# A change to a kernel

A Trainium2 kernel in raw Bass. Each change is traced through the code before it is run; then its result is given, and at the end why.

## The inputs

The reference program's inputs, by name, type and shape:

~~~text
x: float32 [8, 128, 256]
ctx_2048: float32 [8, 128, 256]
g_xattn: float32 [1]
g_ffn: float32 [1]
L0_xattn_ssm_kernel: float32 [16, 256]
L0_xattn_D: float32 [16]
L0_ffn_w_gate_up: float32 [2048, 256]
L0_ffn_w_proj: float32 [256, 1024]
~~~

## The kernel

This version passes the check below. Parts that the changes do not touch are left out, as marked.

~~~python
from contextlib import ExitStack
import concourse.bass as bass
from concourse import mybir
ALU = mybir.AluOpType
ACT = mybir.ActivationFunctionType
AX = mybir.AxisListType
F32 = mybir.dt.float32
F16 = mybir.dt.float16
BF16 = mybir.dt.bfloat16
RMAX = bass.bass_isa.ReduceOp.max
P = 128
B, D_MODEL, L = 8, 128, 256
H, HD = 16, 8
HID = 1024
LN_EPS = 1e-5
RMS_EPS = 2.0 ** -23
NB = 4
LB = L // P
UNITS = H * LB * NB
HU = LB * NB
WRAP = 12
PAIRS = 36
ROWS_A, ROWS_B = 5, 3
WIDE = 16
HG = 4
MB = HID // P
W_ORDER = (0, 2, 1, 3)
R = HID // P
GROUP = 64
CW = 512
CHUNKS = 2 * HID // CW
TOK = NB * P
def flamingo_layer(nc, x, ctx_in, g_xattn, g_ffn, w_turned, d_skip, w_gu, w_proj, out):
    ctx = ExitStack()
    with ctx:
        def sb(name, shape, dt):
            return ctx.enter_context(nc.sbuf_tensor(name, shape, dt))
        def sem(name):
            return ctx.enter_context(nc.semaphore(name))
        def view(buf, offset, *dims):
            row = 1
            for n in buf.shape[1:]:
                row *= n
            return bass.AP(tensor=buf, offset=offset, ap=[[row, P], *[list(d) for d in dims]])
# ... lines 45 to 48 left out
        toep = sb("toep", [P, H, L], F32)
        k_t = [sb(f"k_t{i}", [P, UNITS * WRAP], F32) for i in range(2)]
        q_t = [sb(f"q_t{i}", [P, UNITS * WRAP], F32) for i in range(2)]
        kv = [sb(f"kv{i}", [P, UNITS * PAIRS], F32) for i in range(2)]
        prod_a = sb("prod_a", [P, HU, ROWS_A, H * HD], F32)
        prod_b = sb("prod_b", [P, 2 * HG * HU * ROWS_B * WIDE], F32)
        fold_b = sb("fold_b", [P, HG * HU * WIDE], F32)
        sum_b = sb("sum_b", [P, HU, H * HD], F32)
# ... lines 57 to 62 left out
        w_scale = sb("w_scale", [P, CHUNKS, LB * CW], BF16)
        w_half = sb("w_half", [P, LB * CW], BF16)
        w_val = sb("w_val", [P, LB * CW], BF16)
        wp_abs = sb("wp_abs", [P, R, L], BF16)
        wp_sgn = sb("wp_sgn", [P, R, L], BF16)
        wp_scale = sb("wp_scale", [P, L], BF16)
# ... lines 69 to 71 left out
        anti = sb("anti", [P, P], F32)
        ones_col = sb("ones_col", [P, 2], F32)
        ones64 = sb("ones64", [P, P], BF16)
        ones8 = sb("ones8", [P, P], BF16)
        pick = sb("pick", [P, 2], BF16)
        d_row = sb("d_row", [P, H], F32)
# ... lines 78 to 83 left out
        minus_half = sb("minus_half", [P, NB], F32)
        s_max = sb("s_max", [P, 4], F32)
        h_scale = sb("h_scale", [P, 4], F32)
        ms = sb("ms", [P, 2 * NB], F32)
        ms_r = sb("ms_r", [P, 2 * NB], F32)
        coef = sb("coef", [P, 2 * NB], F32)
        h_val = sb("h_val", [P, 2, TOK], F32)
        d_eye = kv[1][:, 0:HG * P].rearrange("p (h m) -> p h m", h=HG)
        xt = [k_t[i][:, 0:1024].bitcast(F16).rearrange("p (s d t) -> p s d t", s=2, d=LB) for i in range(2)]
        h_hi = kv[0][:, 0:2048].bitcast(F16).rearrange("p (m t) -> p m t", m=MB)
        h_lo = kv[0][:, 2048:4096].bitcast(F16).rearrange("p (m t) -> p m t", m=MB)
        silu = w_nat[:, 0].rearrange("p r l -> p (r l)").bitcast(F32).rearrange("p (n t) -> p n t", n=2)
        h_sq = w_nat[:, 1].rearrange("p r l -> p (r l)").bitcast(F32).rearrange("p (n t) -> p n t", n=2)
        h_acc = wp_nat[:, 0, :].bitcast(F32)
        ps = ctx.enter_context(nc.psum_tensor("ps", [P, 8, 512], F32))
        TP, YB, GU = 0, 2, 4
        ld_ctx = [sem(f"ld_ctx{i}") for i in range(2)]
        ld_x = [sem(f"ld_x{i}") for i in range(2)]
        ld_t = [sem(f"ld_t{g}") for g in range(H // HG)]
        ld_small = sem("ld_small")
        ld_w = [sem(f"ld_w{n}") for n in range(3)]
        ident_ready = sem("ident_ready")
        consts_ready = sem("consts_ready")
        sel_ready = sem("sel_ready")
        b_zeroed = sem("b_zeroed")
        pool_step = sem("pool_step")
        dve_step = sem("dve_step")
        diag_ready = sem("diag_ready")
        var_ready = sem("var_ready")
        rstd_ready = sem("rstd_ready")
        norm_ready = sem("norm_ready")
        tp_written = sem("tp_written")
        tp_read = sem("tp_read")
        k_ready = [sem(f"k_ready{i}") for i in range(2)]
        q_ready = [sem(f"q_ready{i}") for i in range(2)]
        kv_ready = [sem(f"kv_ready{i}") for i in range(2)]
        y_ready = sem("y_ready")
        y_used = sem("y_used")
        sumb_ready = sem("sumb_ready")
        sum_ready = sem("sum_ready")
        scale_ready = sem("scale_ready")
        clip_ready = sem("clip_ready")
        wq_ready = sem("wq_ready")
        wpq_ready = sem("wpq_ready")
        smax_psum = sem("smax_psum")
        smax_col = sem("smax_col")
# ... lines 130 to 132 left out
        red_ready = sem("red_ready")
# ... lines 134 to 140 left out
        h_ready = sem("h_ready")
# ... lines 142 to 151 left out
        USE_K = (0, 6)
        USE_Q = (2, 8)
        USE_W = {0: 4, 2: 5, 1: 10, 3: 11}
        USE_WP = 12
        N_USES = USE_WP + 2
        ADDS = MB - 1
        def pair_products(eng, i, g):
            n = HG * HU
            k0, o0 = g * n * WRAP, g * n * PAIRS
            eng.tensor_tensor(view(kv[i], o0, (PAIRS, n), (HD, 4), (1, HD)),
                              view(k_t[i], k0, (WRAP, n), (0, 4), (1, HD)),
                              view(k_t[i], k0, (WRAP, n), (1, 4), (1, HD)), ALU.mult)
            eng.tensor_tensor(view(kv[i], o0 + 4 * HD, (PAIRS, n), (1, 4)),
                              view(k_t[i], k0, (WRAP, n), (1, 4)),
                              view(k_t[i], k0 + 4, (WRAP, n), (1, 4)), ALU.mult).then_inc(kv_ready[i], 1)
        def turned_x(i, part, n):
            return xt[i][:, part, :, 2 * P * n:2 * P * (n + 1)].rearrange("p d (b t) -> p b d t", b=2)
        def low_part(eng, i, m):
            n = MB * i + m
            eng.wait_ge(hhi_ready, n + 1)
            eng.tensor_tensor(h_lo[:, m, :], h_val[:, n % 2, :], h_hi[:, m, :], ALU.subtract)\
               .then_inc(hlo_ready[i], 1)
        block = ctx.enter_context(nc.Block())
        @block.sync
        def _(sp):
            def halves(t, i):
                return t[NB * i:NB * (i + 1)].rearrange("b p l -> p b l")
            def load_toeplitz(g):
                src = bass.AP(tensor=w_turned.tensor, offset=HG * g * (P + L), ap=[[1, P], [P + L, HG], [1, L]])
                sp.dma_start(toep[:, HG * g:HG * (g + 1), :], src).then_inc(ld_t[g], 16)
            sp.dma_start(c_nat[:, 0:NB, :], halves(ctx_in, 0)).then_inc(ld_ctx[0], 16)
            sp.dma_start(x_nat[:, 0:NB, :], halves(x, 0)).then_inc(ld_x[0], 16)
            load_toeplitz(0)
            load_toeplitz(1)
            load_toeplitz(2)
            load_toeplitz(3)
            sp.dma_start(c_nat[:, NB:B, :], halves(ctx_in, 1)).then_inc(ld_ctx[1], 16)
            sp.dma_start(x_nat[:, NB:B, :], halves(x, 1)).then_inc(ld_x[1], 16)
            for tb in range(B):
                sp.wait_ge(y_out, tb + 1)
                sp.dma_start(out[tb], x1[:, tb, :]).then_inc(stored, 16)
            sp.wait_ge(stored, 16 * B)
        @block.gpsimd
        def _(pool):
            steps = [0]
            def link(ins):
                steps[0] += 1
                ins.then_inc(pool_step, 1)
                pool.wait_ge(pool_step, steps[0])
            def inv_sqrt(k, n):
                pool.wait_ge(var_ready, n + 1)
                c = k if isinstance(k, slice) else slice(NB * k, NB * (k + 1))
                nc.gpsimd.tensor_tensor(rstd[:, c], var_eps[:, c], minus_half[:, 0:c.stop - c.start], ALU.pow)\
                    .then_inc(rstd_ready, 1)
            def diagonal(g):
                if g == 0:
                    pool.wait_ge(ld_small, 48)
                eye = view(anti, 0, (0, HG), (1, P))
                if g >= 1:
                    pool.wait_ge(diag_ready, g)
                link(nc.gpsimd.tensor_tensor(d_eye, eye, view(d_row, HG * g, (1, HG), (0, P)), ALU.mult))
                pool.wait_ge(ld_t[g], 16)
                t = toep[:, HG * g:HG * (g + 1), P:2 * P]
                nc.gpsimd.tensor_tensor(t, t, d_eye, ALU.add).then_inc(diag_ready, 1)
            def sum_rows_b(i, g):
                n = H // HG * i + g
                pool.wait_ge(y_used, HG * (n + 1))
                if i == 1 and g == 0:
                    pool.wait_ge(red_ready, NB)
                units = HG * HU
                row = [view(prod_b, n % 2 * units * ROWS_B * WIDE + r * WIDE, (ROWS_B * WIDE, units), (1, HD + 3))
                       for r in range(ROWS_B)]
                if n >= 1:
                    pool.wait_ge(sumb_ready, n)
                total = view(fold_b, 0, (WIDE, units), (1, HD + 3))
                link(nc.gpsimd.tensor_tensor(total, row[0], row[1], ALU.add))
                link(nc.gpsimd.tensor_tensor(total, total, row[2], ALU.add))
                nc.gpsimd.tensor_tensor(view(sum_b, HG * HD * g, (HD, HG), (H * HD, HU), (1, HD)),
                                        view(fold_b, 0, (HU * WIDE, HG), (WIDE, HU), (1, HD)),
                                        view(fold_b, HD, (HU * WIDE, HG), (WIDE, HU), (1, HD)),
                                        ALU.add).then_inc(sumb_ready, 1)
            def add_squares(i, m):
                n = MB * i + m
                pool.wait_ge(hsq_ready, n + 1)
                if i == 1 and m == 1:
                    pool.wait_ge(ssq_ready, 1)
                if m >= 2:
                    pool.wait_ge(hacc_ready, ADDS * i + m - 1)
                first = h_sq[:, 0, :] if m == 1 else h_acc
                nc.gpsimd.tensor_tensor(h_acc, first, h_sq[:, m % 2, :], ALU.add).then_inc(hacc_ready, 1)
            def coefs(i):
                pool.wait_ge(ms_ready, i + 1)
                if i == 0:
                    pool.wait_ge(tanh_ready, 1)
                c = slice(NB * i, NB * (i + 1))
                link(nc.gpsimd.tensor_tensor(ms_r[:, c], ms[:, c], minus_half[:], ALU.pow))
                nc.gpsimd.tensor_tensor(coef[:, c], ms_r[:, c], view(g_tanh, 1, (0, NB)), ALU.mult)\
                    .then_inc(coef_ready, 1)
            link(nc.gpsimd.memset(ident[:], 0.0))
            nc.gpsimd.affine_select(out=ident[:], in_=ident[:], compare_op=ALU.not_equal, fill=1.0, base=0,
                                    pattern=[[-1, P]], channel_multiplier=1).then_inc(ident_ready, 1)
            link(nc.gpsimd.memset(anti[:], 0.0))
            link(nc.gpsimd.affine_select(out=anti[:], in_=anti[:], compare_op=ALU.not_equal, fill=1.0, base=1 - P,
                                         pattern=[[1, P]], channel_multiplier=1))
            link(nc.gpsimd.memset(minus_half[:], -0.5))
            inv_sqrt(0, 0)
            diagonal(0)
            nc.gpsimd.memset(ones_col[:], 1.0)
            for n in range(2):
                pool.dma_start(w_nat[:, n, :, :], w_gu[HID * n:HID * (n + 1)].rearrange("(p r) l -> p r l", r=R))\
                    .then_inc(ld_w[n], 16)
            pool.dma_start(wp_nat[:], w_proj.rearrange("(t p) n -> p t n", p=P)).then_inc(ld_w[2], 16)
            nc.gpsimd.memset(fold_b[:], 0.0)
            nc.gpsimd.memset(prod_b[:], 0.0).then_inc(b_zeroed, 1)
            diagonal(1)
            diagonal(2)
            diagonal(3)
            link(nc.gpsimd.memset(ones8[:], 1.0))
            per = GROUP // R
            link(nc.gpsimd.affine_select(out=ones8[:], in_=ones8[:], compare_op=ALU.is_ge, fill=0.0, base=0,
                                         pattern=[[-per, P // per], [0, per]], channel_multiplier=1))
            nc.gpsimd.affine_select(out=ones8[:], in_=ones8[:], compare_op=ALU.is_ge, fill=0.0, base=per - 1,
                                    pattern=[[per, P // per], [0, per]],
                                    channel_multiplier=-1).then_inc(consts_ready, 1)
            inv_sqrt(1, 1)
            sum_rows_b(0, 0)
            pool.wait_ge(diag_ready, H // HG)
            pool.wait_ge(k_ready[1], 1)
            pair_products(nc.gpsimd, 1, 0)
            sum_rows_b(0, 1)
            pair_products(nc.gpsimd, 1, 1)
            sum_rows_b(0, 2)
            pair_products(nc.gpsimd, 1, 2)
            sum_rows_b(0, 3)
            pool.wait_ge(smax_col, 1)
            nc.gpsimd.partition_all_reduce(s_max[:, 1:2], s_max[:, 0:1], P, RMAX).then_inc(smax_all, 1)
            inv_sqrt(slice(2 * NB, 2 * NB + 2), 2)
            inv_sqrt(slice(2 * NB + 2, 3 * NB), 3)
            pair_products(nc.gpsimd, 1, 3)
            for m in range(MB):
                low_part(pool, 0, m)
                if m >= 1:
                    add_squares(0, m)
                if m % 2 == 1:
                    sum_rows_b(1, m // 2)
            inv_sqrt(slice(3 * NB, 3 * NB + 2), 4)
            inv_sqrt(slice(3 * NB + 2, 4 * NB), 5)
            coefs(0)
            for m in range(1, MB):
                add_squares(1, m)
            coefs(1)
        @block.scalar
        def _(act):
            act.dma_start(d_row[:], bass.AP(tensor=d_skip.tensor, offset=0, ap=[[0, P], [1, H]])).then_inc(ld_small, 16)
            for n, g in enumerate((g_xattn, g_ffn)):
                act.dma_start(g_raw[:, n:n + 1], bass.AP(tensor=g.tensor, offset=0, ap=[[0, P], [1, 1]]))\
                   .then_inc(ld_small, 16)
            act.wait_ge(ld_small, 48)
            nc.scalar.activation(g_tanh[:], g_raw[:], ACT.Tanh).then_inc(tanh_ready, 1)
            steps = [0]
            def evac_heads(dst, use, ready):
                for n in range(2):
                    act.wait_ge(tp_written, use + n + 1)
                    for lb in range(LB):
                        ins = nc.scalar.copy(
                            view(dst, lb * NB * WRAP + 2 * n * WRAP, (WRAP, 2), (HU * WRAP, H), (1, HD)),
                            view(ps, (TP + n) * 512 + lb * 256, (P, 2), (HD, H), (1, HD)))
                    ins.then_inc(tp_read, 1)
                act.wait_ge(tp_read, use + 2)
                nc.scalar.copy(view(dst, HD, (WRAP, UNITS), (1, 4)),
                               view(dst, 0, (WRAP, UNITS), (1, 4))).then_inc(ready, 1)
            def evac_w(use, a, s):
                act.wait_ge(tp_written, use + 1)
                bank = ps[:, TP + use % 2, :].bitcast(BF16)
                nc.scalar.activation(a, bank, ACT.Abs)
                nc.scalar.activation(s, bank, ACT.Sign).then_inc(tp_read, 1)
            def evac_scale(k):
                act.wait_ge(sum_ready, k + 1)
                bank = GU + 2 * (k % 2)
                nc.scalar.mul(w_scale[:, W_ORDER[k], :], view(ps, bank * 512, (1, LB * CW)), 1.0 / GROUP)\
                    .then_inc(scale_ready, 1)
            evac_heads(k_t[0], USE_K[0], k_ready[0])
            evac_heads(q_t[0], USE_Q[0], q_ready[0])
# ... lines 335 to 342 left out
            evac_scale(2)
            evac_scale(3)
            for n in range(2):
                r = slice(n * R // 2, (n + 1) * R // 2)
                evac_w(USE_WP + n, wp_abs[:, r, :], wp_sgn[:, r, :])
            act.wait_ge(sum_ready, CHUNKS + 1)
            nc.scalar.mul(wp_scale[:], ps[:, GU, 0:L], 1.0 / GROUP).then_inc(scale_ready, 1)
            def x_high(i):
                for n in range(2):
                    act.wait_ge(xt_psum, 2 * i + n + 1)
                    nc.scalar.copy(turned_x(i, 0, n), view(ps, (TP + n) * 512, (256, 2), (P, LB), (1, P)))\
                       .then_inc(xhi_ready, 1)
            def gate_silu(i, m):
                n = MB * i + m
                act.wait_ge(gate_ready, n + 1)
                if n >= 2:
                    act.wait_ge(h_ready, n - 1)
                nc.scalar.activation(silu[:, n % 2, :], ps[:, GU + 2 * (n % 2), :], ACT.Silu).then_inc(silu_ready, 1)
            def parts_of_h(i, m):
                n = MB * i + m
                act.wait_ge(h_ready, n + 1)
                if i == 1 and m == 0:
                    act.wait_ge(o_ready, NB)
                nc.scalar.copy(h_hi[:, m, :], h_val[:, n % 2, :]).then_inc(hhi_ready, 1)
                if m >= 2:
                    act.wait_ge(hacc_ready, ADDS * i + max(1, m - 2))
                elif i == 1:
                    act.wait_ge(hacc_ready, ADDS)
                nc.scalar.square(h_sq[:, m % 2, :], h_val[:, n % 2, :]).then_inc(hsq_ready, 1)
# ... lines 372 to 379 left out
        def _(dve):
            steps = [0]
            def link(ins):
                steps[0] += 1
                ins.then_inc(dve_step, 1)
                dve.wait_ge(dve_step, steps[0])
            def norm_stats(src, k, i, bs):
                for b in bs:
                    last = nc.vector.bn_stats(stats[:, NB * k + b, :], src[:, NB * i + b, :])
                link(last)
                for b in bs:
                    last = nc.vector.bn_aggr(mv[:, NB * k + b, :], stats[:, NB * k + b, :])
                link(last)
                c = slice(NB * k + bs[0], NB * k + bs[-1] + 1)
                nc.vector.tensor_scalar(var_eps[:, c], mv[:, c, 1], LN_EPS, None, ALU.add).then_inc(var_ready, 1)
            def normalise(src, k, i, bs, turned):
                for b in bs:
                    o = (NB * i + b) * L
                    dst = view(n_nat, o + P - 1, (P, LB), (-1, P)) if turned else view(n_nat, o, (P, LB), (1, P))
                    nc.vector.tensor_scalar(dst, view(src, o, (P, LB), (1, P)), mv[:, NB * k + b, 0:1],
                                            rstd[:, NB * k + b:NB * k + b + 1],
                                            ALU.subtract, ALU.mult).then_inc(norm_ready, 1)
            def products(i, h):
                n = H * i + h
                dve.wait_ge(y_ready, n + 1)
                y0, q0 = (YB + n % 2) * 512, h * HU * WRAP
                a0, b0 = h * HD, h % (2 * HG) * HU * ROWS_B * WIDE
                if n >= 2 * HG and h % HG == 0:
                    dve.wait_ge(sumb_ready, n // HG - 1)
                if n == H:
                    dve.wait_ge(red_ready, NB)
                nc.vector.tensor_tensor(view(prod_a, a0, (ROWS_A * P, HU), (P, 4), (1, HD)),
                                        view(ps, y0, (PAIRS, HU), (HD, 4), (1, HD)),
                                        view(q_t[i], q0, (WRAP, HU), (1, 4), (1, HD)), ALU.mult)
                nc.vector.tensor_tensor(view(prod_a, a0 + 4 * P, (ROWS_A * P, HU), (4, 2), (1, 4)),
                                        view(ps, y0 + 4 * HD, (PAIRS, HU), (0, 2), (1, 4)),
                                        view(q_t[i], q0 + 4, (WRAP, HU), (4, 2), (1, 4)), ALU.mult)
                nc.vector.tensor_tensor(view(prod_b, b0 + 1, (ROWS_B * WIDE, HU), (WIDE + 1, ROWS_B), (1, HD)),
                                        view(ps, y0 + HD, (PAIRS, HU), (HD, ROWS_B), (1, HD)),
                                        view(q_t[i], q0, (WRAP, HU), (0, ROWS_B), (1, HD)),
                                        ALU.mult).then_inc(y_used, 1)
            def clip(k):
                s = w_scale[:, W_ORDER[k], :]
                dve.wait_ge(scale_ready, k + 1)
                nc.vector.tensor_scalar(s, s, 1e-8, None, ALU.max).then_inc(clip_ready, 1)
            def ternary(a, sgn, s, half, val, dst, done):
                nc.vector.tensor_scalar(half, s, 0.5, None, ALU.mult)
                link(nc.vector.tensor_tensor(val, s, a, ALU.subtract))
                link(nc.vector.tensor_tensor(val, a, val, ALU.add))
                link(nc.vector.tensor_tensor(a, a, half, ALU.is_gt))
                link(nc.vector.tensor_tensor(val, val, a, ALU.mult))
                nc.vector.tensor_tensor(dst, val, sgn, ALU.mult).then_inc(done, 1)
            def quantise(k):
                c = W_ORDER[k]
                dve.wait_ge(clip_ready, k + 1)
                dve.wait_ge(wq_ready, k) if k else None
                dst = wq[:, :, CW * c:CW * (c + 1)]
                pair = lambda t: t.rearrange("p (d j) -> p d j", d=LB)
                ternary(*(pair(t) for t in (w_abs[:, c, :], w_sgn[:, c, :], w_scale[:, c, :], w_half[:], w_val[:])),
                        dst, wq_ready)
            def quantise_projection():
                dve.wait_ge(scale_ready, CHUNKS + 1)
                link(nc.vector.tensor_scalar(wp_scale[:], wp_scale[:], 1e-8, None, ALU.max))
                link(nc.vector.tensor_scalar(wp_half[:], wp_scale[:], 0.5, None, ALU.mult))
                s, half = view(wp_scale, 0, (0, R), (1, L)), view(wp_half, 0, (0, R), (1, L))
                link(nc.vector.tensor_tensor(wpq[:], s, wp_abs[:], ALU.subtract))
                link(nc.vector.tensor_tensor(wpq[:], wp_abs[:], wpq[:], ALU.add))
                link(nc.vector.tensor_tensor(wp_abs[:], wp_abs[:], half, ALU.is_gt))
                link(nc.vector.tensor_tensor(wpq[:], wpq[:], wp_abs[:], ALU.mult))
                nc.vector.tensor_tensor(wpq[:], wpq[:], wp_sgn[:], ALU.mult).then_inc(wpq_ready, 1)
            def hidden_scale():
                dve.wait_ge(smax_psum, 1)
                nc.vector.tensor_reduce(s_max[:, 0:1], ps[:, GU + 3, 0:2 * LB * 2 * HID // P], AX.X, ALU.max)\
                    .then_inc(smax_col, 1)
            def hidden_scale_2():
                dve.wait_ge(smax_all, 1)
                link(nc.vector.reciprocal(s_max[:, 2:3], s_max[:, 1:2]))
                link(nc.vector.scalar_tensor_tensor(h_scale[:, 0:1], s_max[:, 2:3], 0.5, s_max[:, 2:3],
                                                    ALU.mult, ALU.mult))
                link(nc.vector.scalar_tensor_tensor(h_scale[:, 1:2], h_scale[:, 0:1], RMS_EPS, h_scale[:, 0:1],
                                                    ALU.mult, ALU.mult))
            def residual(i, b):
                if i == 0 and b == 0:
                    dve.wait_ge(tanh_ready, 1)
                dve.wait_ge(red_ready, NB * i + b + 1)
                o = (NB * i + b) * L
                nc.vector.scalar_tensor_tensor(
                    view(x1, o, (P, LB), (1, P)), view(ps, (GU + b) * 512 + P - 1, (P, LB), (-1, P)),
                    g_tanh[:, 0:1], view(x_nat, o, (P, LB), (1, P)), ALU.mult, ALU.add).then_inc(x1_ready, 1)
            def second_norm(i, between):
                for n in range(2):
                    bs = (2 * n, 2 * n + 1)
                    for b in bs:
                        residual(i, b)
                    dve.wait_ge(x1_ready, NB * i + bs[-1] + 1)
                    norm_stats(x1, 2 + i, i, bs)
                for n in range(2):
                    dve.wait_ge(rstd_ready, 3 + 2 * i + n)
                    normalise(x1, 2 + i, i, (2 * n, 2 * n + 1), False)
                    if n == 0:
                        between()
            def x_low(i):
                for n in range(2):
                    dve.wait_ge(xhi_ready, 2 * i + n + 1)
                    nc.vector.tensor_tensor(turned_x(i, 1, n),
                                            view(ps, (TP + n) * 512, (256, 2), (P, LB), (1, P)),
                                            turned_x(i, 0, n), ALU.subtract).then_inc(xlo_ready, 1)
            def hidden(i, m):
# ... lines 488 to 490 left out
                if n >= 2:
# ... lines 492 to 495 left out
                    else:
                        dve.wait_ge(hlo_ready[0], MB - 1 + m)
                nc.vector.scalar_tensor_tensor(h_val[:, n % 2, :], ps[:, GU + 2 * (n % 2) + 1, :], h_scale[:, 0:1],
                                               silu[:, n % 2, :], ALU.mult, ALU.mult).then_inc(h_ready, 1)
            def mean_squares(i):
                dve.wait_ge(ssq_ready, i + 1)
                nc.vector.tensor_scalar(ms[:, NB * i:NB * (i + 1)], ps[:, YB, 0:NB], 1.0 / HID, h_scale[:, 1:2],
                                        ALU.mult, ALU.add).then_inc(ms_ready, 1)
            def result(i, b):
                tb = NB * i + b
                dve.wait_ge(coef_ready, i + 1)
                dve.wait_ge(o_ready, tb + 1)
                nc.vector.scalar_tensor_tensor(x1[:, tb, :], ps[:, TP + tb % 2, 0:L], coef[:, tb:tb + 1],
                                               x1[:, tb, :], ALU.mult, ALU.add).then_inc(y_out, 1)
            nc.vector.memset(pick[:], 0.0)
            link(nc.vector.memset(ones64[:], 0.0))
            for n in range(P // GROUP):
                g0 = GROUP * n
                nc.vector.memset(ones64[g0:g0 + GROUP, g0:g0 + GROUP], 1.0)
                nc.vector.memset(pick[g0:g0 + 1, n:n + 1], 1.0).then_inc(sel_ready, 1)
            dve.wait_ge(ident_ready, 1)
            nc.vector.tensor_copy(ident_b[:], ident[:]).then_inc(sel_ready, 1)
            half = tuple(range(NB))
            dve.wait_ge(ld_x[0], 16)
            norm_stats(x_nat, 0, 0, half)
            dve.wait_ge(k_ready[0], 1)
            pair_products(nc.vector, 0, 0)
            dve.wait_ge(rstd_ready, 1)
            normalise(x_nat, 0, 0, half, True)
            for g in range(1, H // HG):
                pair_products(nc.vector, 0, g)
            dve.wait_ge(q_ready[0], 1)
            dve.wait_ge(b_zeroed, 1)
            for h in range(H):
                products(0, h)
                if h == 3:
                    dve.wait_ge(ld_x[1], 16)
                    norm_stats(x_nat, 1, 1, half)
                if h == 5:
                    dve.wait_ge(rstd_ready, 2)
                    normalise(x_nat, 1, 1, half, True)
                if h == 7:
                    clip(0)
                if h == 8:
                    clip(1)
                    quantise(0)
                if h == 11:
                    quantise(1)
                if h == 13:
                    clip(2)
                if h == 14:
                    clip(3)
            hidden_scale()
            def first_of_second_half():
                hidden_scale_2()
                dve.wait_ge(q_ready[1], 1)
                products(1, 0)
                products(1, 1)
            second_norm(0, first_of_second_half)
            x_low(0)
            for m in range(MB):
                hidden(0, m)
                if m < MB - 1:
                    products(1, 2 * m + 2)
                    products(1, 2 * m + 3)
                if m < 2:
                    quantise(2 + m)
                if m == 3:
                    quantise_projection()
            second_norm(1, lambda: mean_squares(0))
            for b in range(NB):
                result(0, b)
            x_low(1)
            for m in range(MB):
                hidden(1, m)
                if m >= 1:
# ... lines 572 to 574 left out
            for b in range(NB):
                result(1, b)
        @block.tensor
        def _(pe):
            def transpose(dst, src, start=True, stop=True):
                eye = ident if src.dtype == F32 else ident_b
                return nc.tensor.matmul(dst, src, eye[:], start=start, stop=stop, is_transpose=True)
            def tp_bank(use):
                if use >= 2:
                    pe.wait_ge(tp_read, use - 1)
                return TP + use % 2
            def heads(src, i, use):
                for n in range(2):
                    bank = tp_bank(use + n)
                    for lb in range(LB):
                        for b in range(2):
                            last = transpose(ps[:, bank, 256 * lb + P * b:256 * lb + P * (b + 1)],
                                             src[:, NB * i + 2 * n + b, P * lb:P * (lb + 1)])
                    last.then_inc(tp_written, 1)
            def ctx_heads(i):
                pe.wait_ge(ld_ctx[i], 16)
                heads(c_nat, i, USE_K[i])
            def q_heads(i):
                pe.wait_ge(norm_ready, NB * (i + 1))
                heads(n_nat, i, USE_Q[i])
            def conv(i, h):
                n = H * i + h
                if i == 0 and h % HG == 0:
                    pe.wait_ge(diag_ready, h // HG + 1)
                if h % HG == 0:
                    pe.wait_ge(kv_ready[i], h // HG + 1)
                if n >= 2:
                    pe.wait_ge(y_used, n - 1)
                o, w = h * HU * PAIRS, NB * PAIRS
                bank = YB + n % 2
                nc.tensor.matmul(ps[:, bank, 0:2 * w], toep[:, h, P:2 * P], kv[i][:, o:o + 2 * w], start=True, stop=False)
                nc.tensor.matmul(ps[:, bank, w:2 * w], toep[:, h, 0:P], kv[i][:, o:o + w],
                                 start=False, stop=True).then_inc(y_ready, 1)
            def w_transposes(c):
                half, r0 = c * CW // HID, (c * CW % HID) // P
                if c % 2 == 0:
                    pe.wait_ge(ld_w[half], 16)
                bank = ps[:, tp_bank(USE_W[c]), :].bitcast(BF16)
                for n in range(LB):
                    for r in range(CW // P):
                        o = CW * n + P * r
                        last = transpose(bank[:, o:o + P], w_nat[:, half, r0 + r, P * n:P * (n + 1)])
                last.then_inc(tp_written, 1)
            def group_sums(k):
                c = W_ORDER[k]
                pe.wait_ge(tp_read, USE_W[c] + 1)
                if k >= 2:
                    pe.wait_ge(scale_ready, k - 1)
                bank = GU + 2 * (k % 2)
                for n in range(LB):
                    last = nc.tensor.matmul(ps[:, bank + n, :], ones64[:], w_abs[:, c, CW * n:CW * (n + 1)],
                                            start=True, stop=True)
                last.then_inc(sum_ready, 1)
            def wp_transposes():
                pe.wait_ge(ld_w[2], 16)
                for n in range(2):
                    bank = ps[:, tp_bank(USE_WP + n), :].bitcast(BF16)
                    for r in range(R // 2 * n, R // 2 * (n + 1)):
                        for d in range(LB):
                            o = L * (r % (R // 2)) + P * d
                            last = transpose(bank[:, o:o + P], wp_nat[:, d, r::R])
                    last.then_inc(tp_written, 1)
            def wp_sums():
                pe.wait_ge(consts_ready, 1)
                pe.wait_ge(tp_read, N_USES)
                pe.wait_ge(scale_ready, CHUNKS)
                for r in range(R):
                    last = nc.tensor.matmul(ps[:, GU, 0:L], ones8[:], wp_abs[:, r, :], start=(r == 0), stop=(r == R - 1))
                last.then_inc(sum_ready, 1)
            def pick_scales():
                pe.wait_ge(clip_ready, CHUNKS)
                for c in range(CHUNKS):
                    for r in range(LB * CW // P):
                        o = 2 * (LB * CW // P * c + r)
                        last = nc.tensor.matmul(ps[:, GU + 3, o:o + 2], w_scale[:, c, P * r:P * (r + 1)],
                                                pick[:], start=True, stop=True)
                last.then_inc(smax_psum, 1)
            def reduce_rows(i):
                pe.wait_ge(y_used, H * (i + 1))
                pe.wait_ge(sumb_ready, H // HG * (i + 1))
                if i == 0:
                    pe.wait_ge(scale_ready, CHUNKS + 1)
                else:
                    pe.wait_ge(h_ready, MB)
                for b in range(NB):
                    if i == 0 and b == 3:
                        pe.wait_ge(smax_col, 1)
                    for lb in range(LB):
                        u = lb * NB + b
                        dst = ps[:, GU + b, P * lb:P * (lb + 1)]
                        for r in range(ROWS_A):
                            transpose(dst, prod_a[:, u, r, :], r == 0, False)
                        last = transpose(dst, sum_b[:, u, :], False, True)
                    last.then_inc(red_ready, 1)
            def x_transposes(i):
                if i == 0:
                    pe.wait_ge(tp_read, N_USES)
                else:
                    pe.wait_ge(y_out, NB)
                for n in range(2):
                    pe.wait_ge(norm_ready, NB * (2 + i) + 2 * n + 2)
                    for b in range(2):
                        for d in range(LB):
                            last = transpose(ps[:, TP + n, 256 * b + P * d:256 * b + P * (d + 1)],
                                             n_nat[:, NB * i + 2 * n + b, P * d:P * (d + 1)])
                    last.then_inc(xt_psum, 1)
            def gate_up(i, m):
                n = MB * i + m
                bank = GU + 2 * (n % 2)
                if m == 0:
                    pe.wait_ge(xlo_ready, 2 * i + 2)
                if n == 0:
                    pe.wait_ge(wq_ready, 2)
                if n == MB // 2:
                    pe.wait_ge(wq_ready, CHUNKS)
                if n >= 2:
                    pe.wait_ge(h_ready, n - 1)
                for half, ready in enumerate((gate_ready, up_ready)):
                    for d in range(LB):
                        for part in range(2):
                            last = nc.tensor.matmul(ps[:, bank + half, :],
                                                    wq[:, d, HID * half + P * m:HID * half + P * (m + 1)],
                                                    xt[i][:, part, d, :],
                                                    start=(d == 0 and part == 0), stop=(d == 1 and part == 1))
                    last.then_inc(ready, 1)
            def project(i, b):
                tb = NB * i + b
                bank = TP + tb % 2
                if b >= 2:
                    pe.wait_ge(y_out, tb - 1)
                elif b == 0:
                    pe.wait_ge(xlo_ready, 2 * i + 2)
                    pe.wait_ge(wpq_ready, 1)
                t = slice(P * b, P * (b + 1))
                for m in range(MB):
                    if b == 0:
                        pe.wait_ge(hhi_ready, MB * i + m + 1)
                    for part in range(2):
                        if b == 0 and part == 1:
                            pe.wait_ge(hlo_ready[i], m + 1)
                        last = nc.tensor.matmul(ps[:, bank, 0:L], (h_hi, h_lo)[part][:, m, t], wpq[:, m, :],
                                                start=(m == 0 and part == 0), stop=(m == MB - 1 and part == 1))
                last.then_inc(o_ready, 1)
            def sum_squares(i):
                pe.wait_ge(hacc_ready, ADDS * (i + 1))
                pe.wait_ge(y_used, 2 * H)
                for b in range(NB):
                    last = nc.tensor.matmul(ps[:, YB, b:b + 1], h_acc[:, P * b:P * (b + 1)], ones_col[:, 0:1],
                                            start=True, stop=True)
                last.then_inc(ssq_ready, 1)
            pe.wait_ge(ident_ready, 1)
            ctx_heads(0)
# ... lines 732 to 752 left out
                if h == 11:
                    group_sums(2)
                if h == 12:
                    group_sums(3)
                if h == 13:
                    wp_transposes()
            wp_sums()
            pick_scales()
            reduce_rows(0)
            conv(1, 0)
            conv(1, 1)
            x_transposes(0)
            for m in range(MB):
                gate_up(0, m)
                if m < MB - 1:
                    conv(1, 2 * m + 2)
                    conv(1, 2 * m + 3)
            project(0, 0)
            reduce_rows(1)
            sum_squares(0)
            project(0, 1)
            project(0, 2)
            project(0, 3)
            x_transposes(1)
            for m in range(MB):
                gate_up(1, m)
            project(1, 0)
            sum_squares(1)
            for b in range(1, NB):
                project(1, b)
def kernel(x, ctx_2048, g_xattn, g_ffn, L0_xattn_ssm_kernel, L0_xattn_D, L0_ffn_w_gate_up, L0_ffn_w_proj):
# ... lines 784 to 794 left out
    args = [nc.dram_tensor(name, a.shape, mybir.dt.from_np(a.dtype), kind="ExternalInput").ap()
            for name, a in arrays.items()]
    out = nc.dram_tensor("out", (B, D_MODEL, L), F32, kind="ExternalOutput").ap()
# ... lines 798 to 800 left out
~~~

## The check

Each version is built for the chip and then run in the instruction-level simulator with its race detector on. The run must end, and the outputs must be finite and agree with the reference within bounds. A version can fail by a data race, a semaphore race, a deadlock, NaN or inf, wrong values, a read of memory that it has not written, or a refusal by the build. The simulator fills memory that was never written with NaN and refuses most reads of bytes that still belong to an earlier tile.

## Change 1, to the kernel above

~~~diff
--- before.py
+++ after.py
@@ -88,7 +88,7 @@
         ms_r = sb("ms_r", [P, 2 * NB], F32)
         coef = sb("coef", [P, 2 * NB], F32)
         h_val = sb("h_val", [P, 2, TOK], F32)
-        d_eye = kv[1][:, 0:HG * P].rearrange("p (h m) -> p h m", h=HG)
+        d_eye = kv[1][:, 0:H * P].rearrange("p (h m) -> p h m", h=H)
         xt = [k_t[i][:, 0:1024].bitcast(F16).rearrange("p (s d t) -> p s d t", s=2, d=LB) for i in range(2)]
         h_hi = kv[0][:, 0:2048].bitcast(F16).rearrange("p (m t) -> p m t", m=MB)
         h_lo = kv[0][:, 2048:4096].bitcast(F16).rearrange("p (m t) -> p m t", m=MB)
@@ -105,7 +105,6 @@
         ident_ready = sem("ident_ready")
         consts_ready = sem("consts_ready")
         sel_ready = sem("sel_ready")
-        b_zeroed = sem("b_zeroed")
         pool_step = sem("pool_step")
         dve_step = sem("dve_step")
         diag_ready = sem("diag_ready")
@@ -204,15 +203,10 @@
                 nc.gpsimd.tensor_tensor(rstd[:, c], var_eps[:, c], minus_half[:, 0:c.stop - c.start], ALU.pow)\
                     .then_inc(rstd_ready, 1)
             def diagonal(g):
-                if g == 0:
-                    pool.wait_ge(ld_small, 48)
-                eye = view(anti, 0, (0, HG), (1, P))
-                if g >= 1:
-                    pool.wait_ge(diag_ready, g)
-                link(nc.gpsimd.tensor_tensor(d_eye, eye, view(d_row, HG * g, (1, HG), (0, P)), ALU.mult))
+                h = slice(HG * g, HG * (g + 1))
                 pool.wait_ge(ld_t[g], 16)
-                t = toep[:, HG * g:HG * (g + 1), P:2 * P]
-                nc.gpsimd.tensor_tensor(t, t, d_eye, ALU.add).then_inc(diag_ready, 1)
+                nc.gpsimd.tensor_tensor(toep[:, h, P:2 * P], toep[:, h, P:2 * P], d_eye[:, h, :], ALU.add)\
+                    .then_inc(diag_ready, 1)
             def sum_rows_b(i, g):
                 n = H // HG * i + g
                 pool.wait_ge(y_used, HG * (n + 1))
@@ -253,19 +247,22 @@
             link(nc.gpsimd.memset(anti[:], 0.0))
             link(nc.gpsimd.affine_select(out=anti[:], in_=anti[:], compare_op=ALU.not_equal, fill=1.0, base=1 - P,
                                          pattern=[[1, P]], channel_multiplier=1))
-            link(nc.gpsimd.memset(minus_half[:], -0.5))
-            inv_sqrt(0, 0)
-            diagonal(0)
-            nc.gpsimd.memset(ones_col[:], 1.0)
+            nc.gpsimd.memset(minus_half[:], -0.5)
             for n in range(2):
                 pool.dma_start(w_nat[:, n, :, :], w_gu[HID * n:HID * (n + 1)].rearrange("(p r) l -> p r l", r=R))\
                     .then_inc(ld_w[n], 16)
             pool.dma_start(wp_nat[:], w_proj.rearrange("(t p) n -> p t n", p=P)).then_inc(ld_w[2], 16)
-            nc.gpsimd.memset(fold_b[:], 0.0)
-            nc.gpsimd.memset(prod_b[:], 0.0).then_inc(b_zeroed, 1)
+            pool.wait_ge(ld_small, 48)
+            link(nc.gpsimd.tensor_tensor(d_eye, view(anti, 0, (0, H), (1, P)), view(d_row, 0, (1, H), (0, P)), ALU.mult))
+            inv_sqrt(0, 0)
+            diagonal(0)
             diagonal(1)
+            pair_products(nc.gpsimd, 0, 2)
             diagonal(2)
+            pair_products(nc.gpsimd, 0, 3)
             diagonal(3)
+            inv_sqrt(1, 1)
+            sum_rows_b(0, 0)
             link(nc.gpsimd.memset(ones8[:], 1.0))
             per = GROUP // R
             link(nc.gpsimd.affine_select(out=ones8[:], in_=ones8[:], compare_op=ALU.is_ge, fill=0.0, base=0,
@@ -273,20 +270,18 @@
             nc.gpsimd.affine_select(out=ones8[:], in_=ones8[:], compare_op=ALU.is_ge, fill=0.0, base=per - 1,
                                     pattern=[[per, P // per], [0, per]],
                                     channel_multiplier=-1).then_inc(consts_ready, 1)
-            inv_sqrt(1, 1)
-            sum_rows_b(0, 0)
+            sum_rows_b(0, 1)
             pool.wait_ge(diag_ready, H // HG)
             pool.wait_ge(k_ready[1], 1)
             pair_products(nc.gpsimd, 1, 0)
-            sum_rows_b(0, 1)
+            sum_rows_b(0, 2)
+            sum_rows_b(0, 3)
             pair_products(nc.gpsimd, 1, 1)
-            sum_rows_b(0, 2)
-            pair_products(nc.gpsimd, 1, 2)
-            sum_rows_b(0, 3)
             pool.wait_ge(smax_col, 1)
             nc.gpsimd.partition_all_reduce(s_max[:, 1:2], s_max[:, 0:1], P, RMAX).then_inc(smax_all, 1)
             inv_sqrt(slice(2 * NB, 2 * NB + 2), 2)
             inv_sqrt(slice(2 * NB + 2, 3 * NB), 3)
+            pair_products(nc.gpsimd, 1, 2)
             pair_products(nc.gpsimd, 1, 3)
             for m in range(MB):
                 low_part(pool, 0, m)
@@ -294,9 +289,9 @@
                     add_squares(0, m)
                 if m % 2 == 1:
                     sum_rows_b(1, m // 2)
+            coefs(0)
             inv_sqrt(slice(3 * NB, 3 * NB + 2), 4)
             inv_sqrt(slice(3 * NB + 2, 4 * NB), 5)
-            coefs(0)
             for m in range(1, MB):
                 add_squares(1, m)
             coefs(1)
@@ -346,7 +341,7 @@
                 r = slice(n * R // 2, (n + 1) * R // 2)
                 evac_w(USE_WP + n, wp_abs[:, r, :], wp_sgn[:, r, :])
             act.wait_ge(sum_ready, CHUNKS + 1)
-            nc.scalar.mul(wp_scale[:], ps[:, GU, 0:L], 1.0 / GROUP).then_inc(scale_ready, 1)
+            nc.scalar.mul(wp_scale[:], ps[:, TP, 0:L], 1.0 / GROUP).then_inc(scale_ready, 1)
             def x_high(i):
                 for n in range(2):
                     act.wait_ge(xt_psum, 2 * i + n + 1)
@@ -449,7 +444,7 @@
                 nc.vector.tensor_tensor(wpq[:], wpq[:], wp_sgn[:], ALU.mult).then_inc(wpq_ready, 1)
             def hidden_scale():
                 dve.wait_ge(smax_psum, 1)
-                nc.vector.tensor_reduce(s_max[:, 0:1], ps[:, GU + 3, 0:2 * LB * 2 * HID // P], AX.X, ALU.max)\
+                nc.vector.tensor_reduce(s_max[:, 0:1], ps[:, TP + 1, 0:2 * LB * 2 * HID // P], AX.X, ALU.max)\
                     .then_inc(smax_col, 1)
             def hidden_scale_2():
                 dve.wait_ge(smax_all, 1)
@@ -507,6 +502,9 @@
                 dve.wait_ge(o_ready, tb + 1)
                 nc.vector.scalar_tensor_tensor(x1[:, tb, :], ps[:, TP + tb % 2, 0:L], coef[:, tb:tb + 1],
                                                x1[:, tb, :], ALU.mult, ALU.add).then_inc(y_out, 1)
+            nc.vector.memset(ones_col[:], 1.0)
+            nc.vector.memset(fold_b[:], 0.0)
+            nc.vector.memset(prod_b[:], 0.0)
             nc.vector.memset(pick[:], 0.0)
             link(nc.vector.memset(ones64[:], 0.0))
             for n in range(P // GROUP):
@@ -522,29 +520,22 @@
             pair_products(nc.vector, 0, 0)
             dve.wait_ge(rstd_ready, 1)
             normalise(x_nat, 0, 0, half, True)
-            for g in range(1, H // HG):
-                pair_products(nc.vector, 0, g)
+            pair_products(nc.vector, 0, 1)
             dve.wait_ge(q_ready[0], 1)
-            dve.wait_ge(b_zeroed, 1)
             for h in range(H):
                 products(0, h)
-                if h == 3:
+                if h == 6:
                     dve.wait_ge(ld_x[1], 16)
                     norm_stats(x_nat, 1, 1, half)
-                if h == 5:
+                if h == 8:
                     dve.wait_ge(rstd_ready, 2)
                     normalise(x_nat, 1, 1, half, True)
-                if h == 7:
-                    clip(0)
-                if h == 8:
-                    clip(1)
-                    quantise(0)
-                if h == 11:
-                    quantise(1)
-                if h == 13:
-                    clip(2)
-                if h == 14:
-                    clip(3)
+            clip(0)
+            quantise(0)
+            clip(1)
+            quantise(1)
+            clip(2)
+            clip(3)
             hidden_scale()
             def first_of_second_half():
                 hidden_scale_2()
@@ -558,11 +549,11 @@
                 if m < MB - 1:
                     products(1, 2 * m + 2)
                     products(1, 2 * m + 3)
-                if m < 2:
-                    quantise(2 + m)
-                if m == 3:
-                    quantise_projection()
-            second_norm(1, lambda: mean_squares(0))
+                if m in (1, 2):
+                    quantise(1 + m)
+            quantise_projection()
+            mean_squares(0)
+            second_norm(1, lambda: None)
             for b in range(NB):
                 result(0, b)
             x_low(1)
@@ -578,7 +569,8 @@
         def _(pe):
             def transpose(dst, src, start=True, stop=True):
                 eye = ident if src.dtype == F32 else ident_b
-                return nc.tensor.matmul(dst, src, eye[:], start=start, stop=stop, is_transpose=True)
+                return nc.tensor.matmul(dst, src, eye[:], start=start, stop=stop, is_transpose=True,
+                                        skip_group_check=True)
             def tp_bank(use):
                 if use >= 2:
                     pe.wait_ge(tp_read, use - 1)
@@ -644,36 +636,40 @@
                 pe.wait_ge(tp_read, N_USES)
                 pe.wait_ge(scale_ready, CHUNKS)
                 for r in range(R):
-                    last = nc.tensor.matmul(ps[:, GU, 0:L], ones8[:], wp_abs[:, r, :], start=(r == 0), stop=(r == R - 1))
+                    last = nc.tensor.matmul(ps[:, TP, 0:L], ones8[:], wp_abs[:, r, :], start=(r == 0), stop=(r == R - 1))
                 last.then_inc(sum_ready, 1)
             def pick_scales():
                 pe.wait_ge(clip_ready, CHUNKS)
                 for c in range(CHUNKS):
                     for r in range(LB * CW // P):
                         o = 2 * (LB * CW // P * c + r)
-                        last = nc.tensor.matmul(ps[:, GU + 3, o:o + 2], w_scale[:, c, P * r:P * (r + 1)],
+                        last = nc.tensor.matmul(ps[:, TP + 1, o:o + 2], w_scale[:, c, P * r:P * (r + 1)],
                                                 pick[:], start=True, stop=True)
                 last.then_inc(smax_psum, 1)
-            def reduce_rows(i):
-                pe.wait_ge(y_used, H * (i + 1))
-                pe.wait_ge(sumb_ready, H // HG * (i + 1))
-                if i == 0:
-                    pe.wait_ge(scale_ready, CHUNKS + 1)
+            def reduce_rows(i, second):
+                if second:
+                    pe.wait_ge(sumb_ready, H // HG * (i + 1))
                 else:
-                    pe.wait_ge(h_ready, MB)
+                    pe.wait_ge(y_used, H * (i + 1))
+                    if i == 0:
+                        pe.wait_ge(scale_ready, CHUNKS)
+                    else:
+                        pe.wait_ge(h_ready, MB)
                 for b in range(NB):
-                    if i == 0 and b == 3:
-                        pe.wait_ge(smax_col, 1)
                     for lb in range(LB):
                         u = lb * NB + b
                         dst = ps[:, GU + b, P * lb:P * (lb + 1)]
-                        for r in range(ROWS_A):
-                            transpose(dst, prod_a[:, u, r, :], r == 0, False)
-                        last = transpose(dst, sum_b[:, u, :], False, True)
-                    last.then_inc(red_ready, 1)
+                        if second:
+                            last = transpose(dst, sum_b[:, u, :], False, lb == LB - 1)
+                        else:
+                            for r in range(ROWS_A):
+                                transpose(dst, prod_a[:, u, r, :], lb == 0 and r == 0, False)
+                    if second:
+                        last.then_inc(red_ready, 1)
             def x_transposes(i):
                 if i == 0:
-                    pe.wait_ge(tp_read, N_USES)
+                    pe.wait_ge(scale_ready, CHUNKS + 1)
+                    pe.wait_ge(smax_col, 1)
                 else:
                     pe.wait_ge(y_out, NB)
                 for n in range(2):
@@ -756,9 +752,10 @@
                     group_sums(3)
                 if h == 13:
                     wp_transposes()
+            reduce_rows(0, False)
             wp_sums()
             pick_scales()
-            reduce_rows(0)
+            reduce_rows(0, True)
             conv(1, 0)
             conv(1, 1)
             x_transposes(0)
@@ -767,12 +764,11 @@
                 if m < MB - 1:
                     conv(1, 2 * m + 2)
                     conv(1, 2 * m + 3)
-            project(0, 0)
-            reduce_rows(1)
+            reduce_rows(1, False)
             sum_squares(0)
-            project(0, 1)
-            project(0, 2)
-            project(0, 3)
+            reduce_rows(1, True)
+            for b in range(NB):
+                project(0, b)
             x_transposes(1)
             for m in range(MB):
                 gate_up(1, m)
~~~

### Trace

1. Hunks in order.
 - `d_eye` grows from `HG` to `H` blocks: `kv[1]` columns 0:2048 of 4608.
 - `b_zeroed` goes, with its increment and its wait.
 - `diagonal` loses its product and its waits on `ld_small` and `diag_ready`. One linked product now fills `d_eye`.
 - Pool start: `minus_half` is unlinked, and `ones_col`, `fold_b`, `prod_b` memsets leave. `pair_products(nc.gpsimd, 0, 2)` and `(…, 0, 3)` arrive. `inv_sqrt(1, 1)` and the `sum_rows_b(0, …)` calls move earlier.
 - Pool later: pairs (1,2) and (1,3) follow `inv_sqrt` 2 and 3. `coefs(0)` precedes `inv_sqrt` 4 and 5.
 - `wp_scale` reads bank `TP`; `hidden_scale` reads `TP + 1`; the PE writers follow.
 - DVE: three memsets arrive, groups 2 and 3 of the first half leave, norms and clips move, `mean_squares(0)` moves before `second_norm(1, …)`.
 - PE: `skip_group_check`, `reduce_rows` split by `second`, `x_transposes(0)` with new waits, projections after the reduction.

2. `d_eye`: does it fit, and is it free? 16 × 128 = 2048 columns fit in 4608. The linked product completes before `diagonal(0)`. The next writer is `pair_products(nc.gpsimd, 1, 0)`, after `pool.wait_ge(diag_ready, H // HG)`, so all four additions have finished. `d_row` is covered by `pool.wait_ge(ld_small, 48)`, and `anti` by its own links. This closes.

3. `minus_half` without a link: its reader is `inv_sqrt(0, 0)`. Between them stands the linked `d_eye` product, a later Pool instruction. Each Q7 core runs its shares in turn, so completion of that product on every core puts the memset behind it, and the read uses each core's own partitions. Closed by that link.

4. Removing `b_zeroed`: `prod_b` and `fold_b` are now zeroed on DVE, ahead of DVE's own `products`. Pool reads them only after `pool.wait_ge(y_used, HG * (n + 1))`, raised by a later DVE instruction. Several linked DVE instructions separate the memsets from `products(0, 0)`. `ones_col` is read by PE after `y_used` reaches 32. These orders hold.

5. The added `pair_products(nc.gpsimd, 0, 2)`: with g = 2, n = 32, k0 = 2 × 32 × 12 = 768 and o0 = 2 × 32 × 36 = 2304. It reads `k_t[0]` columns 768 to 1151 and writes `kv[0]` 2304 to 3455. Who writes `k_t[0]`? ACT does, in `evac_heads(k_t[0], USE_K[0], k_ready[0])`, and only its last copy increments `k_ready[0]`. Does Pool wait for that?

6. The Pool waits up to that call are its own `pool_step` values, `ld_small` ≥ 48, `var_ready` ≥ 1, `ld_t[0]` ≥ 16 and `ld_t[1]` ≥ 16.
 - `ld_small` counts three early ACT DMAs.
 - `ld_t` counts SP loads, which SP issues with no wait before them.
 - `var_ready` ≥ 1 comes from `norm_stats(x_nat, 0, 0, half)`, which DVE runs before `dve.wait_ge(k_ready[0], 1)`.
 - `pair_products` itself contains no wait.
 None carries the completion of the ACT copies. The old DVE caller had that wait just before group 0; the call moved to Pool without it.

7. Could order arise another way? The first Pool wait that follows from DVE work past `k_ready[0]` is `inv_sqrt(1, 1)`, needing `var_ready` ≥ 2, raised after `products(0, 6)`. That comes after both added calls. Context loading ahead of the Toeplitz loads on SP gives no order either: the Trainium skill's DMA page says completion is not FIFO per issuing engine, and the PE transposes and ACT copies come after that load. So the ACT writes and the Pool reads of `k_t[0]` are unordered, for group 2, and for group 3 at columns 1152 to 1535. If Pool runs early, the bytes may still be unwritten.

8. `kv_ready[0]`: DVE increments it for groups 0 and 1, Pool for 2 and 3. `conv(0, 0)` waits for 1 and `conv(0, 4)` for 2. Can Pool's group 2 meet the wait for 1? Nothing orders it after DVE's group 0, so two different increments can meet that wait. PE could then read `kv[0]` columns 0:288 before DVE writes them. This is a second fault, a semaphore race. Pool's increment comes only after its instruction has read `k_t[0]`, so the fault of step 7 is met earlier.

9. Pool cycles: `inv_sqrt(1, 1)` needs `products(0, 6)`, which needs `kv_ready[0]` 2 and `diag_ready` 2, available by then. `products(0, 8)` needs `sumb_ready` 1 from `sum_rows_b(0, 0)`, which needs `y_used` 4. `products(0, 12)` needs the second sum and `y_used` 8. No cycle appears there.

10. PSUM moves: `wp_sums` waits `tp_read` ≥ 14 before using bank 0, and bank 1 was emptied by the same count. `x_transposes(0)` waits `scale_ready` 5 and `smax_col` 1, covering both readers. `reduce_rows(0, False)` waits `scale_ready` 4, so banks 4 to 7 have been read by ACT.

11. Accumulation: one start at lb = 0, r = 0 clears a bank's bits; the lb = 1 columns find clear bits and are overwritten first, as the Trainium skill's PSUM page describes. The later `sum_b` pass adds, and intervening PE work uses banks 0 and 1 (first half) or 2 (`sum_squares`). `red_ready` rises only in the second pass, after `sumb_ready`. Values stand.

12. Tail order: `sum_squares(0)` needs `hacc_ready` 7 and `y_used` 32; `mean_squares(0)` then frees `coefs(0)`, and Pool reaches `inv_sqrt` 4 and 5 after it, while DVE has moved on to the residuals. Pool's last `sum_rows_b(1, 3)` precedes `coefs(0)`. No cycle is visible. Lines around `hidden` and the PE opening are left out and are not relied on.

13. Weighing: the missing `k_ready[0]` wait on Pool is unordered on every schedule and touches memory first. The shared `kv_ready[0]` count comes next, and an early Pool read of unwritten `k_t[0]` is only possible. The forecast is a data race on `k_t[0]` between ACT's writes and Pool's reads.

Verdict before the run: it fails with a data race (chance of passing: 4 in 100).

### Result

The version failed with a data race.

~~~text
RaceCondition: Single-core race (core 0)
READ(k_t0) without proper synchronization with prior op WRITE(k_t0) which is Activation instruction #5, but this READ is only synchronized with Activation instructions through #0.
Prior Instruction I-268 : ACT TensorCopy wait:S[tp_written]>=1 out=[dt.float32@k_t0_set:[[1536, 128], [12, 2], [96, 16], [1, 8]]] in=[dt.float32@ps_set:[[4096, 128], [1, 256]]] 
Current Instruction I-103 :  PL TensorTensor out=[dt.float32@kv0_set+2304:[[4608, 128], [36, 32], [1, 32]]] in=[dt.float32@k_t0_set+768:[[1536, 128], [12, 32], [0, 4], [1, 8]], dt.float32@k_t0_set+768:[[1536, 128], [12, 32], [1, 4], [1, 8]]] op=AluOpType.mult 
~~~

## Trying a fix

Step 6 found this: Pool's I-103 reads `k_t0` from 768 with no wait covering ACT's copy I-268, its instruction #5. Step 8's `kv_ready[0]` fault sits behind it. Waiting on Pool for DVE's two increments supplies both orders, since DVE waited for `k_ready[0]` first; waiting for `k_ready[0]` alone would leave step 8's fault.

~~~diff
--- before.py
+++ after.py
@@ -258,4 +258,5 @@
             diagonal(0)
             diagonal(1)
+            pool.wait_ge(kv_ready[0], 2)
             pair_products(nc.gpsimd, 0, 2)
             diagonal(2)
~~~

Pool's products then follow the ACT copies through DVE, and its increments of `kv_ready[0]` can only be the third and fourth. The wait makes no cycle: DVE's group 1 needs only `rstd_ready` 1 from Pool, raised before it, and the first eight heads need only two diagonals. The main risk is the left-out PE opening: normalising the second half now follows `products(0, 8)`, so an early `q_heads(1)` would deadlock. Chance of passing: 82 in 100.

The patched version passed the check.

The pass bears out the missing order on `k_t[0]`, in the simulator; the patched version was not run on a chip. That `kv_ready[0]` alone would have failed is untested. The forecast's "needs only `rstd_ready` 1 from Pool" is false: DVE also waits for `ident_ready`, raised earlier by Pool. The patch cures both faults but adds more order than needed: Pool's group 2 loses its overlap with DVE's groups 0 and 1. Waiting for `k_ready[0]`, with a separate counter for Pool's groups, would keep it.

## Why change 1 failed

The deciding rule, from code and message: a reader on another engine must be ordered after the writer's completion, by a wait on it or through a chain of waits. In the passing kernel DVE ran all four first-half groups behind `dve.wait_ge(k_ready[0], 1)`.

A chip would be exposed too: the Trainium skill's architecture page calls unsynchronised access by independent engines a real hazard. Whether the timing strikes there is not run.

The trace in hindsight. The forecast was right. Steps 5 to 7 decided it and hold. The result settles the doubt of step 7: no other order reaches Pool.

Step 8's second fault, DVE and Pool both raising `kv_ready[0]`, is not in the message. The patched version lacks it, because Pool's increments are ordered after the two that its wait counted. Whether the checker would have reported it in the failing version is not run. Step 12 set the left-out lines aside. The pass agrees with steps 9 to 12, for the simulator only.

To carry over. When part of a loop of calls moves to another engine, list the waits that the old engine had passed before the call. For each one that the call's operands need, find the same order on the new engine, directly or through another engine. Then check whether a counter once raised by one engine in order is now raised by two, and if so whether an increment that a wait does not mean to count is ordered after that wait or after the increments that it counts.
